# A change to a kernel

A Trainium2 kernel in Tile for eight cores. Each change is traced through the code before it is run; then its result is given, and at the end why.

## The inputs

From the reference program:

~~~python
kernel_name = 'mk_flamingo_gated_d1_seqx_r2_70709e'
~~~

The reference program's inputs, by name, type and shape, before any split over the cores:

~~~text
x: bfloat16 [2, 1024, 2048]
ctx_4096: bfloat16 [2, 2048, 2048]
g_xattn: bfloat16 [1]
g_ffn: bfloat16 [1]
L0_xattn_x1_scale: bfloat16 [1]
L0_xattn_x1_zp: bfloat16 [1]
L0_xattn_x2_scale: bfloat16 [1]
L0_xattn_x2_zp: bfloat16 [1]
L0_ffn_A: bfloat16 [4, 16, 2048]
L0_ffn_B: bfloat16 [4, 2048, 16]
L0_ffn_Wr: bfloat16 [4, 2048]
~~~

## The kernel

This version passes the check below.

~~~python
import contextlib
import concourse.bass as bass
import concourse.tile as tile
from concourse import mybir
from concourse.libnrt import ArmIdentity, crosses_d2d, dma_engine_bitmask_d2d, get_dma_mask_from_physical
from concourse.masks import make_identity
BF = mybir.dt.bfloat16
F32 = mybir.dt.float32
U16 = mybir.dt.uint16
ALU = mybir.AluOpType
ACTF = mybir.ActivationFunctionType
ENG = mybir.EngineType
AX = mybir.AxisListType
NARM = 128
PA = {a.logical: a.pa for a in (ArmIdentity(k, n=NARM) for k in range(NARM))}
D = 2048
NT = 8
HALVES = 7
SPLIT = 5
DIRECT = 4
WARM = 24
PLAN = []
class _Px:
    LAST = [None]
    def __init__(self, e): self.e = e
    def __getattr__(self, a):
        f = getattr(self.e, a)
        def g(*p, **kw):
            r = f(*p, **kw)
            if _Px.LAST[0] is None: _Px.LAST[0] = r.ins.name
            _Px.LAST.append(r.ins.name)
            return r
        return g
NS = 512
EPS = 1e-5
SSQ, MID, NEGM, POSM, LOG, PW = 0, 1, 65, 66, 67, 71
CROSS = dma_engine_bitmask_d2d()
def mask_to(src, dst):
    return get_dma_mask_from_physical(PA[src].phys, PA[dst].phys)
def waves(root):
    w = [[], [], [], []]
    for r in range(8):
        a, b = PA[root + r].pnc, PA[root].pnc
        hop = (a // 2) ^ (b // 2)
        w[{0: 0, 3: 1, 1: 2, 2: 3}[hop]].append(r)
    return w
def root_mask(src, dst):
    m = mask_to(src, dst)
    far = PA[src].pnc // 2 != PA[dst].pnc // 2 and not crosses_d2d(PA[src].pnc, PA[dst].pnc)
    return m
def input_shard_spec():
    return {
        "x": ("core_a", None, None),
        "ctx_4096": ("core_a", None, ("core_b", "hbm")),
        "L0_ffn_B": (None, ("core_b", "hbm"), None),
    }
def kernel(tc, ins, outs):
    nc = tc.nc
    x, ctx = ins["x"], ins["ctx_4096"]
    A, Bm, Wr = ins["L0_ffn_A"], ins["L0_ffn_B"], ins["L0_ffn_Wr"]
    out = outs[0]
    groups = [list(range(8))]
    with contextlib.ExitStack() as st:
        cp = st.enter_context(tc.sbuf_pool(name="const", bufs=1))
        w2 = st.enter_context(tc.sbuf_pool(name="w2", bufs=2))
        w3 = st.enter_context(tc.sbuf_pool(name="w3", bufs=3))
        ps_a = st.enter_context(tc.psum_pool(name="psa", bufs=3))
        ps_d = st.enter_context(tc.psum_pool(name="psd", bufs=1))
        ps_t = st.enter_context(tc.psum_pool(name="pst", bufs=2))
        ps_s = st.enter_context(tc.psum_pool(name="pss", bufs=2))
        def T(name, shape, dt=F32):
            return cp.tile(shape, dt, name=name)
        st.enter_context(tc.manual_schedule(engines={ENG.PE, ENG.DVE, ENG.Activation, ENG.Pool, ENG.SP}))
        q1 = [T(f"q1_{t}", [128, 2, 4, 32, 8], BF) for t in range(NT)]
        rcv = [T(f"rcv{t}", [128, 4, PW]) for t in range(NT)]
        gath = [T(f"gath{t}", [128, 8, NS], BF) for t in range(NT)]
        cx = st.enter_context(tc.collective(replica_groups=groups, sems=4 * NT + 4 + 3 * (NT - SPLIT),
                                            shared_outs=[b[:] for b in q1 + rcv + gath]))
        sc = T("sc", [1, 8], BF)
        xt = [T(f"xt{t}", [128, NS], BF) for t in range(2)] + [T(f"xtr{u}", [128, 2, NS], BF) for u in range(3)]
        cc = [T(f"cc{q}", [128, 4, NS], BF) for q in range(4)]
        xr = [T(f"xr{u}", [128, 2, NS], BF) for u in range(4)]
        wn = T("wn", [68, D], BF)
        ws = T("ws", [68, NS], BF)
        bn = T("bn", [128, 4, 4, 16], BF)
        own = x[0].rearrange("(t j r) (q c) -> j t q r c", j=4, r=32, q=4)
        cols = x[0].rearrange("(t p) c -> p t c", p=128)
        Af = A.rearrange("e r i -> (e r) i")
        ctxv = ctx[0].rearrange("(p q i) n -> q p i n", q=4, p=128)
        def xsrc(t):
            return xt[t][:] if t < 2 else xt[1 + t // 2][:, t % 2, :]
        def load_scalar(eng, i, k):
            eng.dma_start(sc[0:1, i:i + 1], ins[k][:].unsqueeze(0))
        def load_own(dst, lo, hi):
            for arm in tc.SwitchCoreId([ENG.SP], n=NARM):
                j = arm.logical % 4
                for t in range(lo, hi):
                    nc.sync.dma_start(dst[:, t - lo, :], own[j, t])
        def load_res(u):
            for arm in tc.SwitchCoreId([ENG.SP], n=NARM):
                j = arm.logical % 4
                nc.sync.dma_start(xr[u][:], cols[:, 2 * u:2 * u + 2, j * NS:(j + 1) * NS])
        def pace(d, after):
            tc.add_manual_dep(d.ins, after.ins.name,
                              mybir.DependencyInfo(mybir.DependencyClass.Sync, mybir.DependencyReason.DATA),
                              reason="pacing")
        def load_ctx(q, h, after=None):
            d = nc.sync.dma_start(cc[q][:, 2 * h:2 * h + 2, :], ctxv[q][:, 2 * h:2 * h + 2, :])
            if after is not None:
                pace(d, after)
        load_scalar(nc.scalar, 0, "L0_xattn_x1_scale")
        load_scalar(nc.scalar, 2, "L0_xattn_x1_zp")
        nc.scalar.preload_act_table_set("natural_log_exp_and_others")
        for arm in tc.SwitchCoreId([ENG.SP], n=NARM):
            for t in range(2):
                nc.sync.dma_start(xt[t][:], own[arm.logical % 4, t])
        load_scalar(nc.sync, 1, "L0_xattn_x2_scale")
        load_scalar(nc.sync, 3, "L0_xattn_x2_zp")
        load_ctx(0, 0)
        load_ctx(0, 1)
        load_ctx(1, 0)
        load_ctx(1, 1)
        load_own(xt[2], 2, 4)
        mk = T("mk", [128, 128])
        mk0 = T("mk0", [128, 32])
        nc.gpsimd.memset(mk0[:], 0.0)
        for k in range(4):
            nc.gpsimd.affine_select(out=mk0[:], in_=mk0[:], compare_op=ALU.not_equal, fill=1.0 / D, base=-32 * k,
                                    pattern=[[-1, 32]], channel_multiplier=1)
        nc.gpsimd.tensor_copy(mk[:].rearrange("p (q r) -> p q r", q=4), mk0[:].unsqueeze(1).to_broadcast([128, 4, 32]))
        ident = T("ident", [128, 128], BF)
        make_identity(nc, ident[:])
        load_scalar(nc.gpsimd, 4, "g_xattn")
        load_scalar(nc.gpsimd, 5, "g_ffn")
        ones = T("ones", [1, 128], BF)
        nc.vector.memset(ones[:], 1.0)
        zz = T("zz", [128, NS], BF)
        nc.vector.memset(zz[:], 0.0)
        tots = [T(f"tot{t}", [128, PW + 4]) for t in range(NT)]
        for t in range(NT):
            nc.vector.memset(tots[t][:, PW:PW + 4], -3.0e38)
        wt = T("wt", [128, 4, 70], BF)
        nc.vector.memset(wt[:, :, 64:65], -1.0 / D)
        nc.vector.memset(wt[:, :, 65:66], 1.0 / D)
        scb = T("scb", [128, 8])
        inv = T("inv", [128, 2])
        z1, z2 = scb[:, 2:3], scb[:, 3:4]
        kx = T("kx", [128, 1])
        kf = T("kf", [128, 1])
        q2 = cc
        bt = T("bt", [128, NS], BF)
        nc.gpsimd.memset(bt[64:128, :], 0.0)
        gms = [T(f"gm{t}", [128, 8, 16], BF) for t in range(NT)]
        for t in range(NT):
            nc.gpsimd.memset(gms[t][:, 4:8, :], 0.0)
        sent, srcs = {}, []
        def group_send(sem, pairs, acquire):
            for arm in tc.SwitchCoreId([ENG.Pool], n=NARM):
                me = arm.logical
                for d in (2, 3, 1, 0):
                    fused(me, me ^ d, sem, pairs(me % 4))
            cx.wait_inc(sem, 64, acquire=acquire, expected_ns=2600)
        def fused(me, p, sem, pieces):
            mask = mask_to(me, p)
            ps = [([bass.Src(a)], [bass.Dst(b, rid=PA[p].rid, pnc=PA[p].pnc, write_sem=sem.sem)]) for a, b in pieces]
            cx.remote_dma_fused([bass.RemoteDMATransfer(dma_engine_mask=mask, pieces=ps)], local_sem=cx.sems[4 * NT])
            sent[me] = sent.get(me, 0) + bin(mask).count("1")
        def slot(t, j):
            return [q1[t][:, h, j] for h in range(2)]
        def pair_send(t, qu):
            for arm in tc.SwitchCoreId([ENG.Pool], n=NARM):
                me = arm.logical
                src = [qu[:, h] for h in range(2)]
                for x, sem in ((2, cx.sems[3 * NT + t]), (1, cx.sems[t]), (0, cx.sems[t])):
                    fused(me, me ^ x, sem, list(zip(src, slot(t, me % 4))))
            cx.wait_inc(cx.sems[3 * NT + t], 16, acquire=[q1[t][:]], expected_ns=2600)
        def forward(t):
            for arm in tc.SwitchCoreId([ENG.Pool], n=NARM):
                me = arm.logical
                piece = slot(t, (me ^ 2) % 4)
                fused(me, me ^ 1, cx.sems[t], list(zip(piece, piece)))
            cx.wait_inc(cx.sems[t], 48, acquire=[q1[t][:]], expected_ns=1600)
        def wave_sems(t):
            return [cx.sems[2 * NT + t]] + [cx.sems[4 * NT + 4 + 3 * (t - SPLIT) + k] for k in range(3)]
        def root_send(t, ot, part=0, parts=1):
            sem = cx.sems[2 * NT + t]
            for arm in tc.SwitchCoreId([ENG.Pool, ENG.SP], n=NARM):
                me = arm.logical
                root = me - me % 8
                cs = slice(part * NS // parts, (part + 1) * NS // parts)
                cx.remote_dma(gath[t][:, me % 8, cs], ot[:, cs], remote_sem=wave_sems(t)[[me % 8 in w for w in waves(root)].index(True)] if t >= SPLIT else sem,
                              pid=PA[root].pnc, routing_id=PA[root].rid, dma_engine_mask=root_mask(me, root), local_sem=cx.sems[4 * NT])
                sent[me] = sent.get(me, 0) + bin(root_mask(me, root)).count("1")
                if part < parts - 1:
                    continue
                if t == NT - 1:
                    cx.wait_inc(cx.sems[4 * NT], sent[me], acquire_for_writing=[b[:] for b in srcs], block_collective=True)
                if me == root:
                    ws = list(zip(wave_sems(t), waves(root))) if t >= SPLIT else [(sem, list(range(8)))]
                    for sm, rs in ws:
                        cx.wait_inc(sm, parts * sum(bin(root_mask(root + r, root)).count("1") for r in rs),
                                    acquire=[gath[t][:, r, :] for r in rs])
                        n = 1 if t == NT - 1 and rs is ws[-1][1] else 2
                        for r in rs[::n]:
                            nc.sync.dma_start(out[r // 4, t * 128:(t + 1) * 128, (r % 4) * NS:(r % 4 + n) * NS],
                                              gath[t][:, r:r + n, :].rearrange("p r c -> p (r c)"))
        steps, users = {}, {}
        LAT = {"PE": 0.2, "DVE": 0.13, "ACT": 0.12, "POOL": 0.1, "DMA": 0.0, "LINK": 0.0}
        def step(name, eng, dur, deps, fn, key, at=0.0, lat=None, slot=None):
            steps[name] = (eng, dur, deps, fn, key, at, LAT[eng] if lat is None else lat, slot)
        def landing(name, at):
            step(name, "DMA", 0.0, [], None, 0.0, at)
        def run():
            free = {e: 0.0 for e in LAT}
            free["DMA"] = -1.0
            fin, todo, held = {}, dict(steps), {}
            while todo:
                best = {}
                for n, (eng, dur, deps, fn, key, at, lat, slot) in todo.items():
                    need = list(deps)
                    if slot is not None:
                        old = held.get(slot[0], [])
                        if len(old) >= slot[1]:
                            need.append(old[-slot[1]])
                    if any(d not in fin for d in need):
                        continue
                    ready = max([at] + [fin[d] for d in need])
                    if eng == "PE" and not n.startswith("main") and deps:
                        ready += 0.1
                    best.setdefault(eng, []).append((ready, key, n))
                pick = None
                for eng, c in best.items():
                    if eng in ("DMA", "LINK"):
                        t0, key, n = min(c)
                        t0 = max(t0, free[eng])
                    else:
                        t0 = max(free[eng], min(c)[0])
                        key, _, n = min((k, r, m) for r, k, m in c if r <= t0)
                        if eng in ("DVE", "ACT"):
                            soon = [(k, r, m) for r, k, m in c if t0 < r < t0 + min(.3, .6 * todo[n][1]) and k < key - .5]
                            if soon:
                                _, t0, n = min(soon)
                    if pick is None or (t0, eng) < pick[:2]:
                        pick = (t0, eng, n)
                t0, eng, n = pick
                _, dur, deps, fn, key, at, lat, slot = todo.pop(n)
                if eng != "DMA":
                    free[eng] = t0 + dur
                fin[n] = t0 + dur + lat
                if slot is not None:
                    held.setdefault(slot[0], []).append(slot[2])
                if PLAN is not None:
                    PLAN.append((t0, eng, n))
                if fn is not None:
                    _Px.LAST[:] = [None]
                    fn()
                    print("PLANROW", round(t0, 3), dur, eng, n, _Px.LAST[0], _Px.LAST[-1])
        R, B = {}, {}
        pe, dve, act, pool = map(_Px, (nc.tensor, nc.vector, nc.scalar, nc.gpsimd))
        def f():
            R["sc"] = ps_s.tile([128, 128], F32, name="small")
            pe.matmul(R["sc"][:, 0:4], ones[:], sc[:, 0:4], start=True, stop=True)
        landing("sc", 12.2)
        step("scmm", "PE", .05, ["sc", "mk0"], f, -30, slot=("small", 2, "inv"))
        step("scb", "DVE", .07, ["scmm"], lambda: dve.tensor_copy(scb[:, 0:4], R["sc"][:, 0:4]), -9)
        step("inv", "DVE", .08, ["scb"], lambda: dve.reciprocal(inv[:], scb[:, 0:2]), -9)
        def prep(t, ready, key, early):
            c = lambda n, w=1, dt=F32: T(f"{n}_{t}", [128, w], dt)
            landing(f"x{t}", ready)
            mv, m2, v, lv, rs, qa, qb = c("mv", 2), c("m2"), c("v"), c("lv"), c("rsx"), c("qa"), c("qb")
            def sq():
                j = w2.tile([128, NS], BF, name="sqj")
                act.activation(j[:], xsrc(t), ACTF.Square, accum_out=mv[:, 1:2])
            def sm():
                if t < 2:
                    dve.reduce_sum(mv[:, 0:1], xsrc(t), axis=AX.X)
                else:
                    j = w2.tile([128, NS], BF, name="sqj")
                    act.activation(j[:], xsrc(t), ACTF.Identity, accum_out=mv[:, 0:1])
            def mm():
                R["mk", t] = ps_s.tile([128, 128], F32, name="small")
                pe.matmul(R["mk", t][:, 0:2], mk[:], mv[:], start=True, stop=True)
            P = lambda i: R["mk", t][:, i:i + 1]
            m = c("m", 2)
            step(f"sq{t}", "ACT", .61, [f"x{t}"], sq, key)
            step(f"sm{t}", "DVE" if t < 2 else "ACT", .6, [f"x{t}"], sm, key)
            step(f"mk{t}", "PE", .13, [f"sq{t}", f"sm{t}"] + (["main000"] if t >= 2 else []), mm, key, slot=("small", 2, f"v{t}"))
            step(f"mv{t}", "DVE", .07, [f"mk{t}"], lambda: dve.tensor_scalar(m[:, 0:1], P(0), -1.0, None, ALU.mult), key)
            step(f"m2{t}", "DVE", .07, [f"mv{t}"], lambda: dve.tensor_scalar(m2[:], m[:, 0:1], m[:, 0:1], EPS, ALU.mult, ALU.subtract), key)
            step(f"v{t}", "DVE", .13, [f"m2{t}"],
                 lambda: dve.tensor_scalar(v[:], P(1), m2[:], EPS, ALU.subtract, ALU.max), key)
            step(f"lv{t}", "ACT", .19, [f"v{t}"], lambda: act.activation(lv[:], v[:], ACTF.Ln), key)
            step(f"rs{t}", "ACT", .1, [f"lv{t}"], lambda: act.activation(rs[:], lv[:], ACTF.Exp, scale=-0.5), key)
            step(f"qa{t}", "DVE", .13, [f"rs{t}", "inv"], lambda: dve.tensor_scalar(qa[:], rs[:], inv[:, 0:1], None, ALU.mult), key)
            step(f"qc{t}", "DVE", .13, [f"qa{t}"], lambda: dve.tensor_scalar(qb[:], m[:, 0:1], qa[:], z1, ALU.mult, ALU.add), key)
            def xu():
                R["xu", t] = w2.tile([128, NS], U16, name="xu")
                if early:
                    dve.tensor_scalar(R["xu", t][:], xsrc(t), qa[:], qb[:], ALU.mult, ALU.add)
                else:
                    act.activation(R["xu", t][:], xsrc(t), ACTF.Identity, bias=qb[:], scale=qa[:])
            def xq():
                R["xq", t] = w2.tile([128, NS], BF, name="xq")
                dve.tensor_scalar(R["xq", t][:], R["xu", t][:], 255.0, z1, ALU.min, ALU.subtract)
            parts = 2 if t < 2 else 1
            def tq(h):
                def f():
                    if h == 0:
                        R["qu", t] = T(f"qu{t}", [128, 2, 32, 8], BF)
                        srcs.append(R["qu", t])
                    src = R["xq", t][:].rearrange("p (c h b) -> p h b c", h=2, b=8)
                    dst = R["qu", t][:].rearrange("p h r b -> p h b r")
                    d = dve.transpose(dst[:, h], src[:, h]) if parts == 2 else dve.transpose(dst, src)
                    if t < 2 and h == 1:
                        (mid_loads, late_loads)[t](d)
                return f
            def snd(h):
                def f():
                    if t < DIRECT:
                        hs = range(2) if parts == 1 else (h,)
                        sem = cx.sems[t] if h == 0 else cx.sems[4 * NT + 2 + t]
                        group_send(sem, lambda j: [(R["qu", t][:, k], q1[t][:, k, j]) for k in hs], [q1[t][:, k] for k in hs])
                    else:
                        pair_send(t, R["qu", t])
                return f
            if early:
                step(f"xu{t}", "DVE", .32, [f"qc{t}"], xu, key, slot=("xu", 2, f"xq{t}"))
            else:
                step(f"xu{t}", "ACT", .71, [f"qc{t}"], xu, key, slot=("xu", 2, f"xq{t}"))
            step(f"xq{t}", "DVE", .26, [f"xu{t}"], xq, key, slot=("xq", 2, f"qu{t}"))
            for h in range(parts):
                n = f"{t}" if h == parts - 1 else f"{t}a"
                step(f"qu{n}", "DVE", .06 + .53 / parts, [f"xq{t}"] + ([f"qu{t}a"] if n == f"{t}" and parts > 1 else []), tq(h), key)
                step(f"qs{n}", "POOL", .3 / parts, [f"qu{n}"], snd(h), key, lat=1.0)
                step(f"ql{n}", "LINK", .4 if t < 2 else 1.3 if t >= DIRECT else 2.0, [f"qs{n}"], None, key, lat=0.3 if t < DIRECT else .6)
            if t >= DIRECT:
                step(f"qf{t}", "POOL", .3, [f"ql{t}"], lambda: forward(t), key, lat=1.5)
        def ctx_half(q, h, ready, eng, key):
            sl = slice(2 * h, 2 * h + 2)
            landing(f"c{q}{h}", ready)
            def p1():
                R["cu", q, h] = w3.tile([128, 2, NS], U16, name="cu")
                cu = R["cu", q, h]
                if eng == "ACT":
                    act.activation(cu[:], cc[q][:, sl, :], ACTF.Identity, bias=z2, scale=inv[:, 1:2])
                else:
                    (dve if eng == "DVE" else pool).tensor_scalar(cu[:], cc[q][:, sl, :], inv[:, 1:2], z2, ALU.mult, ALU.add)
            step(f"ca{q}{h}", eng, {"ACT": 1.13, "DVE": .46, "POOL": 1.17}[eng], [f"c{q}{h}", "inv"], p1, key,
                 slot=("cu", 3, f"cb{q}{h}"))
            step(f"cb{q}{h}", "DVE", .4, [f"ca{q}{h}"], lambda: dve.tensor_scalar(
                q2[q][:, sl, :], R["cu", q, h][:], 255.0, z2, ALU.min, ALU.subtract), key)
        landing("wn", 24.5)
        landing("sg", 14.8)
        landing("bn", 27.5)
        csum = T("csum", [68, 2])
        wc = T("wc", [68, NS], BF)
        def f0(h):
            return lambda: act.activation(wn[:, h * 1024:(h + 1) * 1024], wn[:, h * 1024:(h + 1) * 1024],
                                          ACTF.Copy, scale=1.0 / D, accum_out=csum[:, h:h + 1])
        step("cs0", "ACT", 1.0, ["wn"], f0(0), 0.05)
        step("cs1", "ACT", 1.0, ["cs0"], f0(1), 0.05)
        step("wc", "DVE", .26, ["cs1"], lambda: dve.tensor_scalar(wc[:], ws[:], csum[:, 0:1], csum[:, 1:2], ALU.subtract, ALU.subtract), 0.05)
        def f():
            R["wtp"] = ps_t.tile([128, 4, 128], BF, name="tp")
            for i in range(4):
                pe.transpose(R["wtp"][:, i, 0:68], wc[:, i * 128:(i + 1) * 128], ident[0:68, 0:68])
        step("wtp", "PE", .25, ["wc"], f, 0.05, slot=("tp", 2, "wt2"))
        step("wt1", "DVE", .35, ["wtp"], lambda: dve.tensor_copy(wt[:, :, 0:64], R["wtp"][:, :, 0:64]), 0.05)
        step("wt2", "DVE", .1, ["wtp"], lambda: dve.tensor_copy(wt[:, :, 66:70], R["wtp"][:, :, 64:68]), 0.05)
        g, ga, te, sgn, tn = (T(n, [128, 2]) for n in ("g", "ga", "te", "sgn", "tn"))
        def f():
            R["sg"] = ps_s.tile([128, 128], F32, name="small")
            pe.matmul(R["sg"][:, 0:2], ones[:], sc[:, 4:6], start=True, stop=True)
        step("sgmm", "PE", .05, ["sg", "main010"], f, -.5, at=19.0, slot=("small", 2, "g"))
        chain = [
            ("g", "DVE", lambda: dve.tensor_copy(g[:], R["sg"][:, 0:2])),
            ("ga", "DVE", lambda: dve.scalar_tensor_tensor(ga[:], g[:], -1.0, g[:], ALU.mult, ALU.max)),
            ("te", "ACT", lambda: act.activation(te[:], ga[:], ACTF.Exp, scale=-2.0)),
            ("sgn", "DVE", lambda: dve.tensor_scalar(sgn[:], g[:], 0.0, 2.0, ALU.is_ge, ALU.mult)),
            ("tn", "DVE", lambda: dve.tensor_scalar(tn[:], te[:], -1.0, 1.0, ALU.mult, ALU.add)),
            ("tn2", "DVE", lambda: dve.scalar_tensor_tensor(tn[:], sgn[:], -1.0, tn[:], ALU.add, ALU.mult)),
            ("te2", "DVE", lambda: dve.tensor_scalar(te[:], te[:], 1.0, None, ALU.add)),
            ("te3", "DVE", lambda: dve.reciprocal(te[:], te[:])),
            ("tn3", "DVE", lambda: dve.tensor_tensor(tn[:], tn[:], te[:], ALU.mult)),
            ("kx", "DVE", lambda: dve.tensor_scalar(kx[:], tn[:, 0:1], scb[:, 0:1], scb[:, 1:2], ALU.mult, ALU.mult)),
            ("kf", "DVE", lambda: dve.tensor_scalar(kf[:], tn[:, 1:2], 4.0, None, ALU.mult)),
        ]
        prev = "sgmm"
        for n, e, fn in chain:
            step(n, e, .13 if e == "DVE" else .19, [prev], fn, 0.02)
            prev = n
        bnr = T("bnr", [128, 4, 4, 16], BF)
        step("bnr", "DVE", .25, ["bn"], lambda: dve.tensor_copy(bnr[:].rearrange("p o e r -> p e o r"), bn[:]), 0.6)
        def f():
            R["btp"] = ps_t.tile([128, 4, 128], BF, name="tp")
            for o in range(4):
                pe.transpose(R["btp"][0:64, o, :], bnr[:, o, :, :].rearrange("p e r -> p (e r)"), ident[:])
        step("btp", "PE", .25, ["bnr"], f, 0.6, slot=("tp", 2, "bt"))
        step("bt", "ACT", .48, ["btp"], lambda: act.copy(bt[0:64, :].rearrange("k (p o) -> k o p", o=4), R["btp"][0:64, :, :]), 0.6)
        order = [(0, 0), (0, 1), (1, 0), (1, 1), (0, 2), (1, 2), (0, 3), (1, 3)]
        order += [(t, q) for t in range(2, NT) for q in range(4)]
        def unit(t, q, i):
            def f():
                if q == 0 and i == 0:
                    R["acc", t] = ps_a.tile([128, NS], F32, name="at")
                pe.matmul(R["acc", t][:], q1[t][:, q // 2].rearrange("p j r b -> p (j r) b")[:, :, 4 * (q % 2) + i], q2[q][:, i, :],
                          start=(q == 0 and i == 0), stop=(q == 3 and i == 3))
            return f
        prev = []
        for n, (t, q) in enumerate(order):
            for i in range(4):
                nm = f"main{t}{q}{i}"
                step(nm, "PE", .263, prev + [f"ql{t}a" if t < 2 and q < 2 else f"ql{t}" if t < DIRECT else f"qf{t}", f"cb{q}{i // 2}"], unit(t, q, i), 100 + n, lat=(.2 if (q, i) == (3, 3) else 0.0),
                     slot=("acc", 3, f"x2{t}") if (q, i) == (0, 0) else None)
                prev = [nm]
        def post(t):
            y = tots[t]
            c = lambda n, w=1: T(f"{n}{t}", [128, w])
            nv, lv, rs, m8, dd, ex, ge, sg, ff = c("nv"), c("lvg"), c("rsg"), c("m8", 8), c("dd", 4), c("ex", 4), c("ge", 4), c("sgs"), c("f")
            gm = gms[t]
            def x2():
                R["x2", t] = w3.tile([128, NS], BF, name="x2b", bufs=5)
                dve.scalar_tensor_tensor(R["x2", t][:], R["acc", t][:], kx[:], xr[t // 2][:, t % 2, :], ALU.mult, ALU.add)
            def tp():
                R["tp", t] = ps_t.tile([128, 4, 128], BF, name="tp")
                for i in range(4):
                    pe.transpose(R["tp", t][:, i, :], R["x2", t][:, i * 128:(i + 1) * 128], ident[:])
            def xt_():
                R["xt", t] = w2.tile([128, 4, 128], BF, name="x2t")
                act.copy(R["xt", t][:], R["tp", t][:])
            def pay():
                R["pay", t] = T(f"pay{t}", [128, PW])
                srcs.append(R["pay", t])
            def ssq():
                pay()
                j = w2.tile([128, NS], BF, name="sqj")
                if t < NT - 1:
                    act.activation(j[:], R["x2", t][:], ACTF.Square, scale=float(D) ** -0.5, accum_out=R["pay", t][:, SSQ:SSQ + 1])
                else:
                    dve.scalar_tensor_tensor(j[:], R["x2", t][:], 1.0 / D, R["x2", t][:], ALU.mult, ALU.mult,
                                             accum_out=R["pay", t][:, SSQ:SSQ + 1])
            def mid():
                R["mid", t] = ps_s.tile([128, 128], F32, name="small")
                for i in range(4):
                    pe.matmul(R["mid", t][:, 0:70], R["xt", t][:, i, :], wt[:, i, :], start=(i == 0), stop=(i == 3))
            def pc():
                act.copy(R["pay", t][:, 1:PW], R["mid", t][:, 0:70])
            def snd():
                group_send(cx.sems[NT + t], lambda j: [(R["pay", t][:], rcv[t][:, j, :])], [rcv[t][:]])
            def gt():
                R["gp", t] = ps_s.tile([128, 128], BF, name="small")
                pe.transpose(R["gp", t][:], gm[:].rearrange("p e r -> p (e r)"), ident[:])
            def ge_():
                R["gt", t] = T(f"gt{t}", [128, 128], BF)
                act.copy(R["gt", t][:], R["gp", t][:])
            parts = 2 if t >= HALVES else 1
            def dl(h):
                def f():
                    R["dl", t, h] = ps_d.tile([128, NS], F32, name="dl") if h == 0 else ps_a.tile([128, NS], F32, name="at")
                    cs = slice(h * NS // parts, (h + 1) * NS // parts)
                    pe.matmul(R["dl", t, h][:, cs], R["gt", t][:], bt[:, cs], start=True, stop=True)
                return f
            def fo(h):
                def f():
                    if h == 0:
                        R["ot", t] = T(f"ot{t}", [128, NS], BF)
                        srcs.append(R["ot", t])
                    cs = slice(h * NS // parts, (h + 1) * NS // parts)
                    dve.scalar_tensor_tensor(R["ot", t][:, cs], R["dl", t, h][:, cs], ff[:], R["x2", t][:, cs], ALU.mult, ALU.add)
                return f
            K = float(t)
            E = K - 3.0 if t >= NT - 2 else K
            w = [f"fo{t - 5}"] if t >= 5 else []
            step(f"x2{t}", "DVE", .663, [f"main{t}33", "kx"] + w, x2, E)
            step(f"tp{t}", "PE", .28, [f"x2{t}"], tp, E, slot=("tp", 2, f"xt{t}"))
            step(f"xt{t}", "ACT", .48, [f"tp{t}"], xt_, E, slot=("x2t", 2, f"mid{t}"))
            step(f"ssq{t}", "ACT" if t < NT - 1 else "DVE", .61, [f"x2{t}"], ssq, K + .5 if t < NT - 1 else E)
            step(f"mid{t}", "PE", .25, [f"xt{t}", "wt1", "wt2"], mid, E, slot=("small", 2, f"pc{t}"))
            step(f"pc{t}", "ACT", .12, [f"mid{t}", f"ssq{t}"], pc, E - 1.5)
            step(f"ps{t}", "POOL", .3, [f"pc{t}", f"ssq{t}"], snd, E, lat=.9)
            step(f"pl{t}", "LINK", .7, [f"ps{t}"], None, K, lat=.5)
            K = K - 1.6 if t == NT - 1 else K
            step(f"y{t}", "DVE", .365, [f"pl{t}"], lambda: dve.reduce_sum(y[:, 0:PW], rcv[t][:].rearrange("p s c -> p c s"), axis=AX.X), K)
            step(f"nv{t}", "DVE", .13, [f"y{t}"], lambda: dve.tensor_scalar(nv[:], y[:, NEGM:NEGM + 1], y[:, POSM:POSM + 1], y[:, SSQ:SSQ + 1], ALU.mult, ALU.add), K)
            step(f"nw{t}", "DVE", .13, [f"nv{t}"], lambda: dve.tensor_scalar(nv[:], nv[:], 0.0, EPS, ALU.max, ALU.add), K)
            step(f"m8{t}", "DVE", .08, [f"y{t}"], lambda: dve.max(m8[:], y[:, LOG:LOG + 8]), K + .01)
            step(f"dd{t}", "DVE", .13, [f"m8{t}"], lambda: dve.tensor_scalar(dd[:], y[:, LOG:LOG + 4], m8[:, 0:1], None, ALU.subtract), K + .01)
            step(f"lvg{t}", "ACT", .19, [f"nw{t}"], lambda: act.activation(lv[:], nv[:], ACTF.Ln), K)
            step(f"rsg{t}", "ACT", .1, [f"lvg{t}"], lambda: act.activation(rs[:], lv[:], ACTF.Exp, scale=-0.5), K)
            step(f"ex{t}", "ACT", .19, [f"rsg{t}", f"dd{t}"], lambda: act.activation(ex[:], dd[:], ACTF.Exp, scale=rs[:]), K)
            step(f"ge{t}", "DVE", .13, [f"ex{t}"], lambda: dve.scalar_tensor_tensor(
                ge[:], y[:, LOG:LOG + 4], m8[:, 1:2], ex[:], ALU.is_ge, ALU.mult, accum_out=sg[:]), K)
            step(f"gm{t}", "DVE", .13, [f"ge{t}"], lambda: dve.tensor_tensor(
                gm[:, 0:4, :], y[:, MID:MID + 64].rearrange("p (e r) -> p e r", e=4),
                ge[:].unsqueeze(2).to_broadcast([128, 4, 16]), ALU.mult), K)
            step(f"f{t}", "DVE", .08, [f"ge{t}"], lambda: dve.reciprocal(ff[:], sg[:]), K + .02)
            step(f"ff{t}", "DVE", .19, [f"f{t}", f"rsg{t}", "kf"], lambda: dve.tensor_scalar(ff[:], ff[:], rs[:], kf[:], ALU.mult, ALU.mult), K + .02)
            step(f"gp{t}", "PE", .11, [f"gm{t}"], gt, K, slot=("small", 2, f"gt{t}"))
            step(f"gt{t}", "ACT", .16, [f"gp{t}"], ge_, K)
            for h in range(parts):
                n = f"{t}" if h == parts - 1 else f"{t}a"
                step(f"dl{n}", "PE", .263 / parts, [f"gt{t}", "bt"] + ([f"dl{t}a"] if n == f"{t}" and parts > 1 else []), dl(h), K,
                     slot=("dl", 1, f"fo{t}") if h == 0 else None)
                step(f"fo{n}", "DVE", .663 / parts + .03 * (parts - 1), [f"dl{n}", f"ff{t}"], fo(h), K)
                step(f"os{n}", "POOL", .3, [f"fo{n}"] + ([f"ps{t + 2}"] if 1 <= t <= 5 else []) + ([f"os{t}a"] if n == f"{t}" and parts > 1 else []),
                     lambda h=h: root_send(t, R["ot", t], h, parts), K, lat=1.0)
                step(f"ol{n}", "LINK", 3.2 / parts, [f"os{n}"], None, K)
        def mid_loads(after):
            load_ctx(2, 0, after)
            load_ctx(2, 1)
        def late_loads(after):
            load_ctx(3, 0, after)
            load_ctx(3, 1)
            nc.sync.dma_start(wn[0:64, :], Af)
            nc.sync.dma_start(wn[64:68, :], Wr[:, :])
            for arm in tc.SwitchCoreId([ENG.SP], n=NARM):
                j = arm.logical % 4
                nc.sync.dma_start(ws[0:64, :], Af[:, j * NS:(j + 1) * NS])
                nc.sync.dma_start(ws[64:68, :], Wr[:, j * NS:(j + 1) * NS])
            load_res(0)
            load_own(xt[3], 4, 6)
            load_own(xt[4], 6, 8)
            for e in range(4):
                nc.sync.dma_start(bn[:, e, :, :], Bm[e].rearrange("(p o) r -> p o r", p=128))
            load_res(1)
            load_res(2)
            load_res(3)
        prep(0, 11.45, -8, True)
        prep(1, 12.1, -7, True)
        ctx_half(0, 0, 13.9, "POOL", -7.4)
        ctx_half(0, 1, 14.7, "ACT", -6.5)
        ctx_half(1, 0, 15.1, "POOL", -5)
        ctx_half(1, 1, 15.9, "ACT", -4.5)
        ctx_half(2, 0, 20.2, "POOL", -4)
        ctx_half(2, 1, 21.0, "ACT", -3.5)
        ctx_half(3, 0, 22.8, "POOL", -3)
        ctx_half(3, 1, 23.6, "ACT", -2.5)
        prep(2, 17.2, -2, True)
        prep(3, 17.2, -1, True)
        for t, at in ((4, 26.0), (5, 26.0), (6, 27.0), (7, 27.0)):
            prep(t, at, {4: -.5, 5: .4, 6: .9, 7: 1.4}[t], True)
        for t in range(NT):
            post(t)
        dum = ps_d.tile([128, NS], F32, name="dl")
        def dummy():
            pe.matmul(dum[:], zz[:, 0:128], zz[:], start=True, stop=True)
        for n, dep, cnt in (("warm2", "mk1", 7),):
            step(n, "PE", .43 * cnt, [dep], lambda cnt=cnt: [dummy() for _ in range(cnt)], -20)
        run()
~~~

## The check

Each version is built for the chip and then run in the instruction-level simulator with its race detector on. The run must end, and the outputs must be finite and agree with the reference within bounds. A version can fail by a data race, a semaphore race, a deadlock, NaN or inf, wrong values, a read of memory that it has not written, or a refusal by the build. The simulator fills memory that was never written with NaN and refuses most reads of bytes that still belong to an earlier tile. Tile gives a tile its slot at its first write; tiles of one tag take their slots in the order in which the code first writes them, while other ready work may be reordered; a deadlock over slots is found when the kernel is built.

## Change 1, to the kernel above

~~~diff
--- before.py
+++ after.py
@@ -264,8 +264,48 @@
         step("scmm", "PE", .05, ["sc", "mk0"], f, -30, slot=("small", 2, "inv"))
         step("scb", "DVE", .07, ["scmm"], lambda: dve.tensor_copy(scb[:, 0:4], R["sc"][:, 0:4]), -9)
         step("inv", "DVE", .08, ["scb"], lambda: dve.reciprocal(inv[:], scb[:, 0:2]), -9)
+        def stats(ts, ready, key):
+            n, u = len(ts), f"p{ts[0]}"
+            c = lambda k, w=n: T(f"{k}_{u}", [128, w])
+            mv, m, m2, v, lv, rs, qa, qb = c("mv", 2 * n), c("m"), c("m2"), c("v"), c("lv"), c("rs"), c("qa"), c("qb")
+            def total(t, i, fn):
+                def f():
+                    j = w2.tile([128, NS], BF, name="sqj")
+                    act.activation(j[:], xsrc(t), fn, accum_out=mv[:, i:i + 1])
+                return f
+            def mm():
+                R["mk", u] = ps_s.tile([128, 128], F32, name="small")
+                pe.matmul(R["mk", u][:, 0:2 * n], mk[:], mv[:], start=True, stop=True)
+            P = lambda i: R["mk", u][:, i * n:(i + 1) * n]
+            for k, t in enumerate(ts):
+                landing(f"x{t}", ready)
+                step(f"sm{t}", "ACT", .61, [f"x{t}"], total(t, k, ACTF.Identity), key)
+                step(f"sq{t}", "ACT", .61, [f"x{t}"], total(t, n + k, ACTF.Square), key)
+                R["qa", t], R["qb", t] = qa[:, k:k + 1], qb[:, k:k + 1]
+            chain = [
+                ("mk", "PE", .13, mm),
+                ("mv", "DVE", .07, lambda: dve.tensor_scalar(m[:], P(0), -1.0, None, ALU.mult)),
+                ("m2", "DVE", .13, lambda: dve.tensor_tensor(m2[:], m[:], m[:], ALU.mult)),
+                ("v", "DVE", .13, lambda: dve.scalar_tensor_tensor(v[:], P(1), EPS, m2[:], ALU.add, ALU.subtract)),
+                ("vm", "DVE", .13, lambda: dve.tensor_scalar(v[:], v[:], EPS, None, ALU.max)),
+                ("lv", "ACT", .1, lambda: act.activation(lv[:], v[:], ACTF.Ln)),
+                ("rs", "ACT", .1, lambda: act.activation(rs[:], lv[:], ACTF.Exp, scale=-0.5)),
+                ("qa", "DVE", .13, lambda: dve.tensor_scalar(qa[:], rs[:], inv[:, 0:1], None, ALU.mult)),
+                ("qb", "DVE", .13, lambda: dve.tensor_tensor(qb[:], m[:], qa[:], ALU.mult)),
+                ("qc", "DVE", .13, lambda: dve.tensor_scalar(qb[:], qb[:], z1, None, ALU.add)),
+            ]
+            prev = [f"s{w}{t}" for t in ts for w in "qm"] + ["main000", "inv"]
+            for k, eng, dur, fn in chain:
+                nm = f"{k}{u}" if k != "qc" else f"qc{ts[0]}"
+                step(nm, eng, dur, prev, fn, key, slot=("small", 2, f"v{u}") if k == "mk" else None)
+                prev = [nm]
+            for t in ts[1:]:
+                step(f"qc{t}", "DMA", 0.0, prev, None, 0.0)
         def prep(t, ready, key, early):
             c = lambda n, w=1, dt=F32: T(f"{n}_{t}", [128, w], dt)
+            if ready is None:
+                qa, qb = R["qa", t], R["qb", t]
+                return quant(t, key, early, qa, qb)
             landing(f"x{t}", ready)
             mv, m2, v, lv, rs, qa, qb = c("mv", 2), c("m2"), c("v"), c("lv"), c("rsx"), c("qa"), c("qb")
             def sq():
@@ -293,12 +333,14 @@
             step(f"rs{t}", "ACT", .1, [f"lv{t}"], lambda: act.activation(rs[:], lv[:], ACTF.Exp, scale=-0.5), key)
             step(f"qa{t}", "DVE", .13, [f"rs{t}", "inv"], lambda: dve.tensor_scalar(qa[:], rs[:], inv[:, 0:1], None, ALU.mult), key)
             step(f"qc{t}", "DVE", .13, [f"qa{t}"], lambda: dve.tensor_scalar(qb[:], m[:, 0:1], qa[:], z1, ALU.mult, ALU.add), key)
+            quant(t, key, early, qa[:], qb[:])
+        def quant(t, key, early, qa, qb):
             def xu():
                 R["xu", t] = w2.tile([128, NS], U16, name="xu")
                 if early:
-                    dve.tensor_scalar(R["xu", t][:], xsrc(t), qa[:], qb[:], ALU.mult, ALU.add)
+                    dve.tensor_scalar(R["xu", t][:], xsrc(t), qa, qb, ALU.mult, ALU.add)
                 else:
-                    act.activation(R["xu", t][:], xsrc(t), ACTF.Identity, bias=qb[:], scale=qa[:])
+                    act.activation(R["xu", t][:], xsrc(t), ACTF.Identity, bias=qb, scale=qa)
             def xq():
                 R["xq", t] = w2.tile([128, NS], BF, name="xq")
                 dve.tensor_scalar(R["xq", t][:], R["xu", t][:], 255.0, z1, ALU.min, ALU.subtract)
@@ -371,23 +413,23 @@
         def f():
             R["sg"] = ps_s.tile([128, 128], F32, name="small")
             pe.matmul(R["sg"][:, 0:2], ones[:], sc[:, 4:6], start=True, stop=True)
-        step("sgmm", "PE", .05, ["sg", "main010"], f, -.5, at=19.0, slot=("small", 2, "g"))
+        step("sgmm", "PE", .05, ["sg", "mk1"], f, -.5, slot=("small", 2, "g"))
         chain = [
-            ("g", "DVE", lambda: dve.tensor_copy(g[:], R["sg"][:, 0:2])),
-            ("ga", "DVE", lambda: dve.scalar_tensor_tensor(ga[:], g[:], -1.0, g[:], ALU.mult, ALU.max)),
+            ("g", "ACT", lambda: act.copy(g[:], R["sg"][:, 0:2])),
+            ("ga", "POOL", lambda: pool.scalar_tensor_tensor(ga[:], g[:], -1.0, g[:], ALU.mult, ALU.max)),
             ("te", "ACT", lambda: act.activation(te[:], ga[:], ACTF.Exp, scale=-2.0)),
-            ("sgn", "DVE", lambda: dve.tensor_scalar(sgn[:], g[:], 0.0, 2.0, ALU.is_ge, ALU.mult)),
-            ("tn", "DVE", lambda: dve.tensor_scalar(tn[:], te[:], -1.0, 1.0, ALU.mult, ALU.add)),
-            ("tn2", "DVE", lambda: dve.scalar_tensor_tensor(tn[:], sgn[:], -1.0, tn[:], ALU.add, ALU.mult)),
-            ("te2", "DVE", lambda: dve.tensor_scalar(te[:], te[:], 1.0, None, ALU.add)),
+            ("sgn", "POOL", lambda: pool.tensor_scalar(sgn[:], g[:], 0.0, 2.0, ALU.is_ge, ALU.mult)),
+            ("tn", "POOL", lambda: pool.tensor_scalar(tn[:], te[:], -1.0, 1.0, ALU.mult, ALU.add)),
+            ("tn2", "POOL", lambda: pool.scalar_tensor_tensor(tn[:], sgn[:], -1.0, tn[:], ALU.add, ALU.mult)),
+            ("te2", "POOL", lambda: pool.tensor_scalar(te[:], te[:], 1.0, None, ALU.add)),
             ("te3", "DVE", lambda: dve.reciprocal(te[:], te[:])),
-            ("tn3", "DVE", lambda: dve.tensor_tensor(tn[:], tn[:], te[:], ALU.mult)),
-            ("kx", "DVE", lambda: dve.tensor_scalar(kx[:], tn[:, 0:1], scb[:, 0:1], scb[:, 1:2], ALU.mult, ALU.mult)),
-            ("kf", "DVE", lambda: dve.tensor_scalar(kf[:], tn[:, 1:2], 4.0, None, ALU.mult)),
+            ("tn3", "POOL", lambda: pool.tensor_tensor(tn[:], tn[:], te[:], ALU.mult)),
+            ("kx", "POOL", lambda: pool.tensor_scalar(kx[:], tn[:, 0:1], scb[:, 0:1], scb[:, 1:2], ALU.mult, ALU.mult)),
+            ("kf", "POOL", lambda: pool.tensor_scalar(kf[:], tn[:, 1:2], 4.0, None, ALU.mult)),
         ]
         prev = "sgmm"
         for n, e, fn in chain:
-            step(n, e, .13 if e == "DVE" else .19, [prev], fn, 0.02)
+            step(n, e, {"DVE": .13, "ACT": .19, "POOL": .15}[e], [prev], fn, -3.2)
             prev = n
         bnr = T("bnr", [128, 4, 4, 16], BF)
         step("bnr", "DVE", .25, ["bn"], lambda: dve.tensor_copy(bnr[:].rearrange("p o e r -> p e o r"), bn[:]), 0.6)
@@ -535,10 +577,13 @@
         ctx_half(2, 1, 21.0, "ACT", -3.5)
         ctx_half(3, 0, 22.8, "POOL", -3)
         ctx_half(3, 1, 23.6, "ACT", -2.5)
-        prep(2, 17.2, -2, True)
-        prep(3, 17.2, -1, True)
-        for t, at in ((4, 26.0), (5, 26.0), (6, 27.0), (7, 27.0)):
-            prep(t, at, {4: -.5, 5: .4, 6: .9, 7: 1.4}[t], True)
+        stats((2, 3), 17.2, -2)
+        stats((4, 5), 26.0, -.5)
+        stats((6, 7), 27.0, .9)
+        prep(2, None, -2, True)
+        prep(3, None, -1, True)
+        for t, key in ((4, -.5), (5, .4), (6, .9), (7, 1.4)):
+            prep(t, None, key, False)
         for t in range(NT):
             post(t)
         dum = ps_d.tile([128, NS], F32, name="dl")
~~~

### Trace

1. The hunks in order.
- Hunk 1 adds `stats(ts, ready, key)`. It makes eight const tiles per pair (`mv_p2` is [128,4], the rest [128,2]), one "small" PSUM tile, and steps `sm`, `sq`, `mkp2` to `qbp2`, `qc2`, `qc3`. `prep` gains a `ready is None` exit.
- Hunk 2 splits the quantising half of `prep` into `quant`, with `qa` and `qb` passed as access patterns.
- Hunk 3 releases `sgmm` after `mk1` instead of `main010` and `at=19.0`. The gate chain moves to Pool, with `g` and `te` on ACT and `te3` on DVE, at key -3.2.
- Hunk 4 calls `stats` for (2,3), (4,5), (6,7), then `prep(t, None, ...)`, with tiles 4 to 7 non-early, so their `xu` is on ACT.

2. Names first. Is `quant` bound when `prep` uses it, and are `R["qa", t]` entries there? `def quant` runs before any `prep(...)` call at the end, and the three `stats` calls come before `prep(2, None, ...)`. `prep(0)` and `prep(1)` pass `qa[:], qb[:]`. The body left in `quant` uses `xsrc`, `z1`, `inv`, `T`, `srcs` and outer helpers, plus `mid_loads` and `late_loads`, which are called only inside `run()`. The old locals `m`, `mv` and `c` are not used there. All names resolve.

3. Step names and dependencies. For ts=(2,3), u="p2": `prev` starts as sq2, sm2, sq3, sm3, main000, inv. The chain yields mkp2, mvp2, m2p2, vp2, vmp2, lvp2, rsp2, qap2, qbp2, qc2. Then `qc3` is a zero-length "DMA" step on qc2. `xu2` waits on qc2 and `xu3` on qc3, as `[f"qc{t}"]` asks. Does any remaining step need a vanished name such as mk2 or v2? `warm2` and `sgmm` use mk1; `scmm` uses mk0; both still come from `prep(0)` and `prep(1)`. Landing `x2` is registered once, because the None exit precedes `landing`. The post steps `x20` to `x27` are distinct from `x2` to `x7`. No dependency is left dangling.

4. Column arithmetic. With n=2, `total(t, k, Identity)` fills columns 0 and 1 with sums; `total(t, n + k, Square)` fills 2 and 3. `mm` reads all of `mv` after all four writes, into PSUM columns 0:4. P(0) is 0:2, the means (mk holds 1/D); P(1) is 2:4, the mean squares. m = -mean, m2 = mean squared, v = (P1 + EPS) - m2, then max with EPS. The old path computed max(P1 - (m2 - EPS), EPS), the same value. qb = m*qa + z1 also matches. For pair (6,7), tile 7 takes `qa[:, 1:2]`, computed from columns 1 and 3. The values agree.

5. Operand legality. `v` takes P(1) from PSUM and m2 from SBUF, so one PSUM tensor input, within the Trainium skill's limit on VectorE. The [128,1] slices at 4-byte offsets are element aligned. `g` leaves PSUM by `act.copy`; every Pool step in the chain reads g, ga, sgn, tn, te or scb, all SBUF tiles, so the rule against GpSimd in PSUM is kept. Pool `tensor_scalar` with two fp32 pointer scalars already has the form of `ca00`. `pool.scalar_tensor_tensor` is a new form on that engine. The Trainium skill does not say whether GpSimd takes it; no printed line refuses it, and this stays a residual build risk.

6. Does `kx` read `scb` before it is written? Its step depends only on `tn3`. `scb` is planned with key -9 after scmm, which needs sc (12.2) and mk0, the latter following x0 at 11.45 plus about 0.6 of sums. sgmm needs "sg" at 14.8, and nine further steps of .13 to .19 precede `kx`, which places it past 16. `scb` at about 13 is emitted first, and Tile's tracking then orders the Pool read behind the DVE write.

7. PSUM "small" slots, two. Likely sequence of releases: v0, inv, v1, g, vp2, and later. sgmm, fourth, needs `old[-2]`, which is inv, emitted. mkp2 then needs the last but one, v1. Every release step reads the tile last: P(0) goes in mvp2, P(1) in vp2, and vmp2 onward touch SBUF only; `g` is the sole reader of R["sg"]. Thus when a slot is taken again, the earlier readers are already in the program. None of these releases depends on a later "small" writer: v's come off mk, g off sgmm. No slot cycle appears.

8. Cross-engine order. Each step is emitted only after its `deps` are in `fin`, so the queues of Pool, ACT and DVE are projections of one topological order. Pool waits on `te` (ACT) and `te3` (DVE), both emitted earlier than their consumers. Could a Pool `wait_inc` in `group_send` be stuck behind the gate chain on another core? All cores carry the same order, sends precede their own wait, and the chain needs nothing remote beyond what was sent earlier. Delay only.

9. Tiles 4 to 7 on ACT: `act.activation(xu, xsrc, Identity, bias=qb, scale=qa)` writes U16 in SBUF, the form that `ca01` uses with pointer scale and bias. The Trainium skill states scale times input plus bias in one rounding, against two on DVE; a borderline quantised value may shift by one step, well inside a bf16 tolerance. The "xu" slots: third xu waits for the xq two before, each xq needing only its own xu. Fine.

10. Loads versus reads: `sq4` reads xt[3], loaded in `late_loads`, emitted at qu1. Landing x4 is 26.0 and qu1's chain starts near 12, so the write is emitted first. xt[2] is loaded before `run()`.

11. Changed timing and the final `wait_inc(cx.sems[4 * NT], sent[me])`: it counts sends emitted so far, so os6 must precede os7. Key 5.4 on tile 7 is ahead of 6.0, but all 16 main7 matmuls (about 4.2) follow main6, and os6 needs no `ps` step beyond fo6. The gap is mains-driven and unchanged by these hunks; os6 stays likely earlier. Semaphores elsewhere are per tile and fixed in count.

12. SBUF shrinks: 48 small const tiles become 24.

13. Weighing: no fault is certain. The riskiest new access is `kx` reading `scb` on Pool without a named dependency; it is closed by `landing("sg", 14.8)` against `step("scb", ..., -9)`. Residual risks are the Pool `scalar_tensor_tensor` at build and the os6/os7 order. The forecast is a pass.

Verdict before the run: it passes the check (chance of passing: 80 in 100).

### Result

The version was refused by the build.

~~~text
ValueError: I-1966: Engine Pool is invalid for TensorScalarPtr instruction. Must be DVE. A scalar_tensor_tensor runs only on the Vector engine (DVE), and the compiler refuses the program. Use nc.vector.scalar_tensor_tensor
~~~

## Trying a fix

Steps 5 and 13 name this form as a residual risk, but the forecast passes it. The message says that a `scalar_tensor_tensor`, built as TensorScalarPtr, runs only on DVE, and Pool was given. Change 1 rewrites two such lines, `ga` and `tn2`, from `dve` to `pool`; either alone is enough for a refusal. The base version had both on DVE. The other Pool lines of the gate chain are `tensor_scalar` and `tensor_tensor`, which the message does not name. A repair that keeps both forms has to put them on DVE. Each step's engine label must move with its call, since `step` uses the label for the planned queue and duration. Returning these two lines keeps the early release after `mk1`, the key -3.2 and the rest of the chain on Pool and ACT, with `te3` on DVE; splitting them on Pool would add instructions and another untried form.

~~~diff
--- before.py
+++ after.py
@@ -417,9 +417,9 @@
         chain = [
             ("g", "ACT", lambda: act.copy(g[:], R["sg"][:, 0:2])),
-            ("ga", "POOL", lambda: pool.scalar_tensor_tensor(ga[:], g[:], -1.0, g[:], ALU.mult, ALU.max)),
+            ("ga", "DVE", lambda: dve.scalar_tensor_tensor(ga[:], g[:], -1.0, g[:], ALU.mult, ALU.max)),
             ("te", "ACT", lambda: act.activation(te[:], ga[:], ACTF.Exp, scale=-2.0)),
             ("sgn", "POOL", lambda: pool.tensor_scalar(sgn[:], g[:], 0.0, 2.0, ALU.is_ge, ALU.mult)),
             ("tn", "POOL", lambda: pool.tensor_scalar(tn[:], te[:], -1.0, 1.0, ALU.mult, ALU.add)),
-            ("tn2", "POOL", lambda: pool.scalar_tensor_tensor(tn[:], sgn[:], -1.0, tn[:], ALU.add, ALU.mult)),
+            ("tn2", "DVE", lambda: dve.scalar_tensor_tensor(tn[:], sgn[:], -1.0, tn[:], ALU.add, ALU.mult)),
             ("te2", "POOL", lambda: pool.tensor_scalar(te[:], te[:], 1.0, None, ALU.add)),
             ("te3", "DVE", lambda: dve.reciprocal(te[:], te[:])),
~~~

Both refused calls return to the engine that the message demands, with operands unchanged, so this refusal is gone. The chain still runs in order through `prev`, and the new Pool to DVE crossings touch tracked SBUF tiles. No tile or semaphore count changes. What remains is a second fault that the build hid: the `is_ge` form on Pool, or a send order shifted by the new plan. These weigh less than the evidence for a pass. Chance of passing: 80 in 100.

The patched version passed the check.

The pass confirms that the two `dve` lines remove the refusal and that nothing else was hidden from this check; the patched version was not run on a chip. The patch cures the fault and gives up only those two links on Pool. "Another untried form" fails for `tn2`: a split needs `tensor_scalar` and a `tensor_tensor` multiply, both already in the chain. No printed line shows another place to mend.

## Why change 1 failed

The rule that decides the case is the builder's own, given in its message: the fused two-operation form that takes a second tensor belongs to the Vector engine alone. Operands, shapes and timing play no part. Before the change the `dve` prefix on both lines protected them. The passing run also shows `tensor_scalar`, even with the two pointer scalars of `kx`, and `tensor_tensor` accepted on Pool. There is no program, so the failure ends at the build.

The trace in hindsight. Step 5 reached the place and left it open, as "a residual build risk"; the lack of a printed refusal was taken as near acceptance, and step 13 called the `kx` read of `scb` the riskiest new access. The kernel gave a hint: its Pool compute calls are `memset`, `affine_select`, `tensor_copy` and `tensor_scalar`, while every `scalar_tensor_tensor` in it is on `dve`. That is evidence, not proof; the refusal itself rests on the builder's rule.

Step 8 asks whether a Pool `wait_inc` in `group_send` could be stuck. By default that call only declares a count and holds no engine, and later accesses to the `acquire=` buffers wait; "Delay only" rested on a wrong picture.

The `kx` read and the os6/os7 order, named as risks in step 13, are in the patched version too, and it passed. The slot sequence of step 7 and the tile count of step 12 hold on recount. Three small statements do not, without effect on the result. Step 7 says that every release step reads the tile last, but `inv` reads only `scb`, and it is the step `scb` before it that reads `R["sc"]`. Step 2 lists `inv` among the names that `quant` uses, but `inv` is read in `prep` and `stats`, not in `quant`. Step 9 says that each `xq` needs only its own `xu`, but the slot `("xq", 2, f"qu{t}")` also makes the third `xq` and each later one wait for the `qu` step of the `xq` two before; that step comes earlier, so there is still no cycle.

To carry over. When a change moves vector work to Pool, check each instruction form against what Pool accepts, not only its operands and memories: `scalar_tensor_tensor` must stay on `nc.vector`, although `tensor_scalar` and `tensor_tensor` passed on Pool here.
